# Reordering of the last pass of a two-convolution block: byte images kept on chip are consumed first, and the early weight scratch is split into its own tensors

A Trainium2 kernel in raw Bass, reviewed for correctness before it was run.

## The reference

~~~python
import numpy as np
import jax
import jax.numpy as jnp
def _softmax(x, axis=-1):
    return jax.nn.softmax(x, axis=axis)
def _gelu(x):
    return jax.nn.gelu(x, approximate=True)
def _silu(x):
    return jax.nn.silu(x)
def _sigmoid(x):
    return jax.nn.sigmoid(x)
def _layernorm(x, axis=-1, eps=1e-5):
    m = jnp.mean(x, axis=axis, keepdims=True)
    v = jnp.var(x, axis=axis, keepdims=True)
    return (x - m) / jnp.sqrt(v + eps)
def _scatter_add(tgt, idx, src, axis=0):
    return tgt.at[idx].add(src)
def _segment_sum(src, seg, n):
    return jax.ops.segment_sum(src, seg, n)
kernel_name = 'mk_conv_seq_d1_conv_nchw128_f72050'
def setup_inputs(seed: int = 0):
    np.random.seed(seed)
    _w = jnp.asarray
    def _rec_inputs():
        import jax
        import jax.numpy as jnp
        _gk = jax.random.key(seed)
        x = -0.0003957 + 1 * jax.random.normal(jax.random.fold_in(_gk, 1), (32, 128, 56, 56), jnp.float32)
        return x
    x = _rec_inputs()
    def _L0_conv_setup():
        import jax, jax.numpy as jnp
        import numpy as np
        WL_W = 8
        WL_A = 8
        EPS = 1e-05
        def _quant_ste(x, bits):
            n = float(2 ** (bits - 1) - 1)
            s = jnp.max(jnp.abs(x)) + 1e-12
            xq = jnp.round(x / s * n) / n * s
            return x + jax.lax.stop_gradient(xq - x)
        def _qconv(x, w):
            xq = _quant_ste(x, WL_A)
            wq = _quant_ste(w, WL_W)
            return jax.lax.conv_general_dilated(xq, wq, window_strides=(1, 1), padding=((1, 1), (1, 1)), dimension_numbers=('NCHW', 'OIHW', 'NCHW'))
        def _bn(x, gamma, beta):
            mean = jnp.mean(x, axis=(0, 2, 3), keepdims=True)
            var = jnp.var(x, axis=(0, 2, 3), keepdims=True)
            xn = (x - mean) * jax.lax.rsqrt(var + EPS)
            return xn * gamma[None, :, None, None] + beta[None, :, None, None]
        key = jax.random.key(seed)
        ks = jax.random.split(key, 3)
        B, C, H, W = (32, 128, 56, 56)
        return {'x': jax.random.normal(ks[0], (B, C, H, W), dtype=jnp.float32), 'w1': jax.random.normal(ks[1], (C, C, 3, 3), dtype=jnp.float32) * 0.05, 'gamma1': jnp.ones((C,), dtype=jnp.float32), 'beta1': jnp.zeros((C,), dtype=jnp.float32), 'w2': jax.random.normal(ks[2], (C, C, 3, 3), dtype=jnp.float32) * 0.05, 'gamma2': jnp.ones((C,), dtype=jnp.float32), 'beta2': jnp.zeros((C,), dtype=jnp.float32)}
    _L0_conv_all = _L0_conv_setup()
    _L0_conv_in = {k: v for k, v in _L0_conv_all.items() if k in ('w1', 'gamma1', 'beta1', 'w2', 'gamma2', 'beta2', )}
    del _L0_conv_all
    return {
        "x": x,
        "L0_conv_w1": _L0_conv_in["w1"],
        "L0_conv_gamma1": _L0_conv_in["gamma1"],
        "L0_conv_beta1": _L0_conv_in["beta1"],
        "L0_conv_w2": _L0_conv_in["w2"],
        "L0_conv_gamma2": _L0_conv_in["gamma2"],
        "L0_conv_beta2": _L0_conv_in["beta2"],
    }
def reference(x, L0_conv_w1, L0_conv_gamma1, L0_conv_beta1, L0_conv_w2, L0_conv_gamma2, L0_conv_beta2):
    import jax
    import jax.numpy as jnp
    def _L0_conv_ref(x, w1, gamma1, beta1, w2, gamma2, beta2):
        import jax, jax.numpy as jnp
        import numpy as np
        WL_W = 8
        WL_A = 8
        EPS = 1e-05
        def _quant_ste(x, bits):
            n = float(2 ** (bits - 1) - 1)
            s = jnp.max(jnp.abs(x)) + 1e-12
            xq = jnp.round(x / s * n) / n * s
            return x + jax.lax.stop_gradient(xq - x)
        def _qconv(x, w):
            xq = _quant_ste(x, WL_A)
            wq = _quant_ste(w, WL_W)
            return jax.lax.conv_general_dilated(xq, wq, window_strides=(1, 1), padding=((1, 1), (1, 1)), dimension_numbers=('NCHW', 'OIHW', 'NCHW'))
        def _bn(x, gamma, beta):
            mean = jnp.mean(x, axis=(0, 2, 3), keepdims=True)
            var = jnp.var(x, axis=(0, 2, 3), keepdims=True)
            xn = (x - mean) * jax.lax.rsqrt(var + EPS)
            return xn * gamma[None, :, None, None] + beta[None, :, None, None]
        identity = x
        out = _qconv(x, w1)
        out = _bn(out, gamma1, beta1)
        out = jax.nn.relu(out)
        out = _qconv(out, w2)
        out = _bn(out, gamma2, beta2)
        out = out + identity
        return jax.nn.relu(out)
    def _gn(v, G=32, eps=1e-5):
        B_, C_, H_, W_ = v.shape
        g = v.reshape(B_, G, C_ // G, H_, W_)
        m = jnp.mean(g, axis=(2, 3, 4), keepdims=True)
        s = jnp.var(g, axis=(2, 3, 4), keepdims=True)
        return ((g - m) / jnp.sqrt(s + eps)).reshape(v.shape)
    def _ln_c(v, eps=1e-6):
        m = jnp.mean(v, axis=1, keepdims=True)
        s = jnp.var(v, axis=1, keepdims=True)
        return (v - m) / jnp.sqrt(s + eps)
    def _ln_t(v, eps=1e-5):
        m = jnp.mean(v, axis=-1, keepdims=True)
        s = jnp.var(v, axis=-1, keepdims=True)
        return (v - m) / jnp.sqrt(s + eps)
    def _to_tokens(v):
        B_, C_, H_, W_ = v.shape
        return v.reshape(B_, C_, H_ * W_).transpose(0, 2, 1)
    def _from_tokens(t, like):
        B_, C_, H_, W_ = like.shape
        return t.transpose(0, 2, 1).reshape(B_, C_, H_, W_)
    x = _L0_conv_ref(x, L0_conv_w1, L0_conv_gamma1, L0_conv_beta1, L0_conv_w2, L0_conv_gamma2, L0_conv_beta2)
    return x
_drawn_inputs = setup_inputs
def setup_inputs(seed=0):
    import zlib
    import numpy as np
    out = dict(_drawn_inputs(seed))
    spreads = {'L0_conv_gamma1': (1.0, 0.2),
     'L0_conv_beta1': (0.0, 0.1),
     'L0_conv_gamma2': (1.0, 0.2),
     'L0_conv_beta2': (0.0, 0.1)}
    factors = {}
    for name, (base, spread) in spreads.items():
        noise = np.random.default_rng([zlib.crc32(name.encode()), seed]).standard_normal(out[name].shape)
        drawn = base * np.exp(spread * noise) if base else spread * noise
        out[name] = jnp.asarray(drawn.astype(out[name].dtype))
    for name, factor in factors.items():
        out[name] = (out[name] * factor).astype(out[name].dtype)
    return out
~~~

## The kernel before

This version passed the check below.

~~~python
from contextlib import ExitStack
import numpy as np
import concourse.bass as bass
from concourse import mybir
ALU = mybir.AluOpType
ACT = mybir.ActivationFunctionType
AX = mybir.AxisListType
F32 = mybir.dt.float32
BF16 = mybir.dt.bfloat16
U8 = mybir.dt.uint8
RMAX = bass.bass_isa.ReduceOp.max
P = 128
LEVELS = 127.0
MAGIC = 12582912.0
TINY = 1e-12
EPS = 1e-5
G = 8
XS = 4
ROWS = 8
def conv_bn_block(nc, x, w1, gamma1, beta1, w2, gamma2, beta2, out):
    B, C, H, W = x.shape
    assert C == P and w1.shape == (P, P, 3, 3) and B % 8 == 0 and H % ROWS == 0
    HW = H * W
    CH = H // ROWS
    CN = ROWS * W
    NG = B // G
    TAPS = 9
    HP, WP = H + 2, W + 2
    BD, AD = 6, 2
    PIECES = ((0, 2 * ROWS + 2), (2 * ROWS + 2, H))
    FIRST_CHUNK = (0, 2)
    TAP_ORDER = [(ky, kx) for ky in (1, 0, 2) for kx in range(3)]
    KEPT = NG - 1
    GB, GC = KEPT, 2 * KEPT
    KEEPERS = tuple(range(0, G, NG))
    AGAIN = tuple(j for j in range(G) if j not in KEEPERS)
    NK, NA = len(KEEPERS), len(AGAIN)
    assert NK * NG == G and NA * NG == KEPT * G and NA % 2 == 0
    assert NA <= G
    TAIL = 4
    TAILS = 2
    WARM_B, WARM_C = 9, 47
    PARTS = ((0, (CH + 1) // 2), ((CH + 1) // 2, CH))
    x_d = x.rearrange("b c h w -> c b (h w)")
    w1_d, w2_d = (w.rearrange("o c h w -> o (c h w)") for w in (w1, w2))
    out_d = out.rearrange("b c h w -> c b (h w)")
    y1_d = nc.dram_tensor("y1_spill", (P, B, HW), F32, kind="Internal").ap()
    z8_d = nc.dram_tensor("z8_spill", (P, KEPT * G, HW), U8, kind="Internal").ap()
    with ExitStack() as ctx:
        def sb(name, shape, dt):
            return ctx.enter_context(nc.sbuf_tensor(name, shape, dt))
        def sem(name):
            return ctx.enter_context(nc.semaphore(name))
        ring = sb("ring", [P, G, HW], F32)
        x_ring = sb("x_ring", [P, XS, HW], F32)
        quant = sb("quant", [P, 2, HP, WP], BF16)
        z8 = sb("z8", [P, 2, HW], U8)
        z8_kept = sb("z8_kept", [P, NA, HW], U8)
        early = sb("early", [P, 2 * P * TAPS * 3 // 2], F32)
        w_raw = early[:, 0:2 * P * TAPS].rearrange("p (n k) -> p n k", n=2)
        w_q = early[:, 2 * P * TAPS:3 * P * TAPS].bitcast(BF16).rearrange("p (n k) -> p n k", n=2)
        x_last = early[:, 0:HW]
        w_t = sb("w_t", [P, 2, TAPS, P], BF16)
        ident = sb("ident", [P, P], BF16)
        stats = sb("stats", [P, G, CH, BD], F32)
        found = sb("found", [P, G, 4], F32)
        moments = sb("moments", [P, B, 4], F32)
        last_max = sb("last_max", [P, CH], F32)
        triples = sb("triples", [P, B, 3], F32)
        total = sb("total", [P, AD], F32)
        x_found = sb("x_found", [P, G], F32)
        x_max = sb("x_max", [P, B - TAILS + TAILS * TAIL], F32)
        par = sb("par", [P, 4], F32)
        magic = sb("magic", [P, 1], F32)
        w_part = sb("w_part", [P, 2], F32)
        x_part = sb("x_part", [P, 1], F32)
        z_part = sb("z_part", [P, 1], F32)
        w_range = sb("w_range", [P, 2], F32)
        x_range = sb("x_range", [P, 1], F32)
        z_range = sb("z_range", [P, 1], F32)
        w_steps = sb("w_steps", [P, 2], F32)
        x_steps = sb("x_steps", [P, 1], F32)
        sink = sb("sink", [P, 1], F32)
        names = ("ge_zero", "sign1", "gamma1_abs", "unit", "unit2", "unit_gamma", "var_eps", "root", "r", "rr",
                 "scale1", "scale2", "minus_shift", "shift2", "top", "top_last", "z_unit", "z_scale", "z_bias")
        numbers = sb("numbers", [P, len(names)], F32)
        def v(name):
            k = names.index(name)
            return numbers[:, k:k + 1]
        spare = ctx.enter_context(nc.psum_tensor("spare", [P, 512], F32))
        bank = [ctx.enter_context(nc.psum_tensor(f"bank{c}", [P, 512], F32)) for c in range(CH)]
        loaded = [sem(f"loaded{j}") for j in range(G)]
        tail_loaded = [[sem(f"tail{m}_loaded{k}") for k in range(TAIL - 1)] + [loaded[G - TAILS + m]]
                       for m in range(TAILS)]
        x_loaded = [sem(f"x_loaded{j}") for j in range(XS)]
        stored = [sem(f"stored{j}") for j in range(G)]
        z8_stored = [sem(f"z8_stored{k}") for k in range(2)]
        z8_loaded = [sem(f"z8_loaded{k}") for k in range(2)]
        x_last_loaded = sem("x_last_loaded")
        w_loaded = sem("w_loaded")
        par_loaded = sem("par_loaded")
        ident_zero = sem("ident_zero")
        ident_ready = sem("ident_ready")
        const_ready = sem("const_ready")
        range_found = sem("range_found")
        part_max = sem("part_max")
        all_max = sem("all_max")
        w_rate = sem("w_rate")
        w_scaled = sem("w_scaled")
        w_rounded = sem("w_rounded")
        w_copied = sem("w_copied")
        rate_ready = sem("rate_ready")
        scaled = sem("scaled")
        q_ready = sem("q_ready")
        chunk_ready = sem("chunk_ready")
        evicted = sem("evicted")
        restored = sem("restored")
        z8_ready = sem("z8_ready")
        sum_done = sem("sum_done")
        relu_done = sem("relu_done")
        step = sem("step")
        var_ready = sem("var_ready")
        root = sem("root")
        aggregated = sem("aggregated")
        item_counted = sem("item_counted")
        kept = sem("kept")
        max_found = sem("max_found")
        block = ctx.enter_context(nc.Block())
        def inside(k):
            return quant[:, k, 1:H + 1, 1:W + 1]
        def bytes_of(k):
            return z8[:, k, :].rearrange("p (h w) -> p h w", w=W)
        def first_image(group):
            return (group % NG) * G
        def load_target(group):
            return (group + 1) * 16
        @block.sync
        def _(sp):
            def load(src, group, j):
                sp.dma_start(ring[:, j:j + 1, :],
                             src[:, bass.ds(first_image(group) + j, 1), :]).then_inc(loaded[j], 16)
            for j in range(G):
                load(x_d, 0, j)
            with sp.Fori(1, NG - 1) as i:
                for j in range(G):
                    sp.wait_ge(range_found, (i - 1) * G + j + 1)
                    load(x_d, i, j)
            for j in range(G - TAILS):
                sp.wait_ge(range_found, (NG - 2) * G + j + 1)
                load(x_d, NG - 1, j)
            for m in range(TAILS):
                j = G - TAILS + m
                sp.wait_ge(range_found, (NG - 2) * G + j + 1)
                for k in range(TAIL):
                    part = slice(k * HW // TAIL, (k + 1) * HW // TAIL)
                    sp.dma_start(ring[:, j, part], x_d[:, B - TAILS + m, part]).then_inc(tail_loaded[m][k], 16)
            with sp.Fori(0, KEPT) as i:
                for j in range(G):
                    item = i * G + j
                    sp.wait_ge(evicted, CH + (item + 1) * CH)
                    sp.dma_start(y1_d[:, bass.ds(first_image(GB + i) + j, 1), :],
                                 ring[:, j:j + 1, :]).then_inc(stored[j], 16)
                    sp.wait_ge(item_counted, item + 1)
                    sp.wait_ge(max_found, item + 1)
                    sp.wait_ge(stored[j], (i + 1) * 16)
                    load(x_d, GB + i + 1, j)
            def identity(i, j):
                image = (first_image(GC + KEPT) + i * NK + KEEPERS.index(j) if j in KEEPERS
                         else (first_image(GC) + i * NA + AGAIN.index(j)) % B)
                sp.dma_start(x_ring[:, j % XS:j % XS + 1, :],
                             x_d[:, bass.ds(image, 1), :]).then_inc(x_loaded[j % XS], 16)
            for j in range(XS):
                identity(0, j)
            sp.wait_ge(w_copied, 2)
            sp.dma_start(x_last, x_d[:, (first_image(GC) + NG * NA - 1) % B, :]).then_inc(x_last_loaded, 16)
            with sp.Fori(0, KEPT) as i:
                for j in range(G):
                    item = i * G + j
                    sp.wait_ge(q_ready, (B + item + 1) * len(PIECES))
                    load(y1_d, GC + i + 1, j)
            def turn(i, last):
                for j in range(G):
                    if j + XS < G - 1 or not last:
                        sp.wait_ge(stored[j], (KEPT + (i + 1) * len(PARTS)) * 16)
                        identity(i + (j + XS) // G, (j + XS) % G)
            with sp.Fori(0, NG - 1) as i:
                turn(i, False)
            turn(NG - 1, True)
            for j in range(G):
                sp.wait_ge(stored[j], (KEPT + NG * len(PARTS)) * 16)
        @block.gpsimd
        def _(pool):
            nc.gpsimd.memset(ident[:], 0.0).then_inc(ident_zero, 1)
            pool.wait_ge(ident_zero, 1)
            nc.gpsimd.affine_select(out=ident[:], in_=ident[:], compare_op=ALU.not_equal, fill=1.0, base=0,
                                    pattern=[[-1, P]], channel_multiplier=1).then_inc(ident_ready, 1)
            pool.wait_ge(part_max, 1)
            nc.gpsimd.partition_all_reduce(w_range[:], w_part[:], P, RMAX).then_inc(all_max, 1)
            pool.wait_ge(part_max, 2)
            nc.gpsimd.partition_all_reduce(x_range[:], x_part[:], P, RMAX).then_inc(all_max, 1)
            pool.wait_ge(part_max, 3)
            nc.gpsimd.partition_all_reduce(z_range[:], z_part[:], P, RMAX).then_inc(all_max, 1)
        @block.tensor
        def _(pe):
            pe.wait_ge(ident_ready, 1)
            for n in range(2):
                pe.wait_ge(w_rounded, n + 1)
                taps = w_q[:, n, :].rearrange("p (c t) -> p t c", t=TAPS)
                for t in range(TAPS):
                    turned = bank[2 * n + t // 8][:].bitcast(BF16)
                    mm = pe.transpose(turned[:, (t % 8) * P:(t % 8 + 1) * P], taps[:, t, :], ident[:])
                mm.then_inc(chunk_ready, 1)
            def convolve(n, first, items, input_ready, inputs_before):
                with pe.Fori(0, items // 2) as i:
                    for j in range(2):
                        item = first + i * 2 + j
                        for c in range(CH):
                            if c in FIRST_CHUNK:
                                piece = FIRST_CHUNK.index(c)
                                pe.wait_ge(input_ready, (inputs_before + i * 2 + j) * len(PIECES) + piece + 1)
                            pe.wait_ge(evicted, item * CH + c + 1)
                            for k, (ky, kx) in enumerate(TAP_ORDER):
                                lo = 1 if c == 0 and ky == 0 else 0
                                hi = ROWS - 1 if c == CH - 1 and ky == 2 else ROWS
                                row = c * ROWS + ky
                                mm = pe.matmul(bank[c][:, lo * W:hi * W], w_t[:, n, ky * 3 + kx, :],
                                               quant[:, j, row + lo:row + hi, kx:kx + W],
                                               start=(k == 0), stop=(k == TAPS - 1))
                            mm.then_inc(chunk_ready, 1)
            def warm_up(products):
                for _ in range(products):
                    pe.matmul(spare[:, 0:CN], w_t[:, 0, 0, :], w_t[:, 1, :, :].rearrange("p t o -> p (t o)")[:, 0:CN],
                              start=True, stop=True)
            pe.wait_ge(w_copied, 2)
            pe.wait_ge(part_max, 2)
            warm_up(WARM_B)
            convolve(0, 0, B, q_ready, 0)
            warm_up(WARM_C)
            convolve(1, B, B, q_ready, B)
            convolve(1, 2 * B, NA * NG, restored, 0)
        @block.scalar
        def _(act):
            act.dma_start(w_raw[:, 0, :], w1_d).then_inc(w_loaded, 16)
            act.dma_start(w_raw[:, 1, :], w2_d).then_inc(w_loaded, 16)
            for k, vec in enumerate((gamma1, beta1, gamma2, beta2)):
                act.dma_start(par[:, k:k + 1], vec.rearrange("(p o) -> p o", o=1)).then_inc(par_loaded, 16)
            act.wait_ge(w_rate, 1)
            nc.scalar.activation(sink[:], magic[:], ACT.Sqrt)
            for n in range(2):
                nc.scalar.activation(w_raw[:, n, :], w_raw[:, n, :], ACT.Identity, bias=magic[:],
                                     scale=w_steps[:, n:n + 1]).then_inc(w_scaled, 1)
            for n in range(2):
                act.wait_ge(chunk_ready, n + 1)
                nc.scalar.copy(w_t[:, n, 0:8, :], bank[2 * n][:].bitcast(BF16).rearrange("p (t o) -> p t o", o=P))
                last = nc.scalar.copy(w_t[:, n, 8, :], bank[2 * n + 1][:].bitcast(BF16)[:, 0:P])
                last.then_inc(w_copied, 1)
            act.wait_ge(w_copied, 2)
            nc.scalar.copy(sink[:], magic[:]).then_inc(evicted, CH)
            def z8_load(i, k):
                act.dma_start(z8[:, k % 2:k % 2 + 1, :],
                              z8_d[:, bass.ds(i * NA + k, 1), :]).then_inc(z8_loaded[k % 2], 16)
            def restore(i, k, on_chip=False, load_next=True):
                if on_chip:
                    source = z8_kept[:, k, :].rearrange("p (h w) -> p h w", w=W)
                else:
                    source = bytes_of(k % 2)
                    act.wait_ge(z8_loaded[k % 2], (i * (NA // 2) + k // 2 + 1) * 16)
                act.wait_ge(chunk_ready, 2 + (2 * B + i * NA + k - 1) * CH)
                for lo, hi in PIECES:
                    nc.scalar.copy(inside(k % 2)[:, lo:hi, :], source[:, lo:hi, :]).then_inc(restored, 1)
                if load_next:
                    act.wait_ge(restored, (i * NA + k + 1) * len(PIECES))
                    z8_load(i + (k + 2) // NA, (k + 2) % NA)
            def scale_item(n, group, j):
                act.wait_ge(loaded[j], load_target(group))
                for lo, hi in PIECES:
                    here = ring[:, j, lo * W:hi * W]
                    if n == 0:
                        op = nc.scalar.activation(here, here, ACT.Identity, bias=magic[:], scale=x_steps[:])
                    else:
                        op = nc.scalar.activation(here, here, ACT.Relu, bias=v("z_bias"), scale=v("z_scale"))
                    op.then_inc(scaled, 1)
            def turn(n, first_group, i, last, keep_bytes=False):
                for j in range(G):
                    if j + 1 < G:
                        scale_item(n, first_group + i, j + 1)
                    elif not last:
                        scale_item(n, first_group + i + 1, 0)
                    if n == 0:
                        item = i * G + j
                        for c in range(CH):
                            act.wait_ge(chunk_ready, 2 + item * CH + c + 1)
                            nc.scalar.copy(ring[:, j, c * CN:(c + 1) * CN], bank[c][:, 0:CN]).then_inc(evicted, 1)
                    elif not last:
                        item = i * G + j
                        act.wait_ge(q_ready, (B + item + 1) * len(PIECES))
                        if keep_bytes and j >= G - NA:
                            there = z8_kept[:, j - (G - NA), :].rearrange("p (h w) -> p h w", w=W)
                            nc.scalar.copy(there, inside(j % 2)).then_inc(z8_ready, 1)
                            continue
                        if j >= 2:
                            act.wait_ge(z8_stored[j % 2], (i * (G // 2) + j // 2) * 16)
                        nc.scalar.copy(bytes_of(j % 2), inside(j % 2)).then_inc(z8_ready, 1)
                        act.wait_ge(z8_ready, item + 1)
                        act.dma_start(z8_d[:, bass.ds(item, 1), :],
                                      z8[:, j % 2:j % 2 + 1, :]).then_inc(z8_stored[j % 2], 16)
                if n == 1 and not last:
                    for k in range(2):
                        act.wait_ge(z8_stored[k], ((i + 1) * (G // 2) - (NA // 2 if keep_bytes else 0)) * 16)
            for n, first_group in ((0, GB), (1, GC)):
                act.wait_ge(rate_ready, n + 1)
                scale_item(n, first_group, 0)
                with act.Fori(0, NG - 1 - n) as i:
                    turn(n, first_group, i, False)
                if n == 1:
                    turn(n, first_group, NG - 2, False, keep_bytes=True)
                turn(n, first_group, NG - 1, True)
                if n == 1:
                    z8_load(0, 0)
                    z8_load(0, 1)
                    restore(0, 0)
                act.wait_ge(var_ready, n + 1)
                nc.scalar.activation(v("root"), v("var_eps"), ACT.Sqrt).then_inc(root, 1)
            def finish(i, j, x_slot):
                for part, (lo, hi) in enumerate(PARTS):
                    if j in KEEPERS:
                        act.wait_ge(sum_done, (i * NK + KEEPERS.index(j)) * len(PARTS) + part + 1)
                    else:
                        act.wait_ge(evicted, CH + (2 * B + i * NA + AGAIN.index(j)) * CH + hi)
                    here = x_slot[:, lo * CN:hi * CN]
                    nc.scalar.activation(here, here, ACT.Relu, bias=v("shift2")).then_inc(relu_done, 1)
                    act.wait_ge(relu_done, (i * G + j) * len(PARTS) + part + 1)
                    act.dma_start(out_image(i, j, lo, hi), here.rearrange("p (o n) -> p o n", o=1)).then_inc(stored[j], 16)
            def out_image(i, j, lo, hi):
                image = (first_image(GC + KEPT) + i * NK + KEEPERS.index(j) if j in KEEPERS
                         else (first_image(GC) + i * NA + AGAIN.index(j)) % B)
                return out_d[:, bass.ds(image, 1), lo * CN:hi * CN]
            def last_pass_turn(i, turns_left):
                for j in range(G):
                    if j in AGAIN:
                        k = AGAIN.index(j) + 1
                        left = turns_left - k // NA
                        if left >= 0:
                            restore(i + k // NA, k % NA, on_chip=(left == 0),
                                    load_next=(left - (k % NA + 2) // NA > 0))
                    finish(i, j, x_last if turns_left == 0 and j == G - 1 else x_ring[:, j % XS, :])
            act.wait_ge(rate_ready, 3)
            with act.Fori(0, NG - 2) as i:
                last_pass_turn(i, 2)
            last_pass_turn(NG - 2, 1)
            last_pass_turn(NG - 1, 0)
        @block.vector
        def _(dve):
            links = [0]
            def link(op):
                links[0] += 1
                op.then_inc(step, 1)
                dve.wait_ge(step, links[0])
            nc.vector.memset(magic[:], MAGIC)
            nc.vector.memset(found[:], 1.0)
            link(nc.vector.memset(quant[:], 0.0))
            dve.wait_ge(w_loaded, 32)
            nc.vector.tensor_reduce(w_part[:], w_raw, AX.X, ALU.max,
                                    apply_absolute_value=True).then_inc(part_max, 1)
            dve.wait_ge(par_loaded, 64)
            link(nc.vector.tensor_scalar(v("ge_zero"), par[:, 0:1], 0.0, None, ALU.is_ge))
            link(nc.vector.tensor_scalar(v("sign1"), v("ge_zero"), 2.0, -1.0, ALU.mult, ALU.add))
            link(nc.vector.tensor_tensor(v("gamma1_abs"), par[:, 0:1], v("sign1"), ALU.mult))
            dve.wait_ge(all_max, 1)
            link(nc.vector.tensor_scalar(w_range[:], w_range[:], TINY, None, ALU.add))
            link(nc.vector.reciprocal(w_steps[:], w_range[:]))
            nc.vector.tensor_scalar(w_steps[:], w_steps[:], LEVELS, None, ALU.mult).then_inc(w_rate, 1)
            def x_ranges(lo, hi):
                with dve.Fori(lo, hi) as i:
                    for j in range(G):
                        dve.wait_ge(loaded[j], load_target(i))
                        nc.vector.tensor_reduce(x_found[:, j:j + 1], ring[:, j, :], AX.X, ALU.max,
                                                apply_absolute_value=True).then_inc(range_found, 1)
                    dve.wait_ge(range_found, (i + 1) * G)
                    nc.vector.tensor_copy(x_max[:, bass.ds(i * G, G)], x_found[:]).then_inc(kept, 1)
                    dve.wait_ge(kept, i + 1)
            x_ranges(0, 1)
            dve.wait_ge(w_scaled, 1)
            nc.vector.tensor_scalar(w_q[:, 0, :], w_raw[:, 0, :], MAGIC, v("sign1"),
                                    ALU.subtract, ALU.mult).then_inc(w_rounded, 1)
            dve.wait_ge(w_scaled, 2)
            nc.vector.tensor_scalar(w_q[:, 1, :], w_raw[:, 1, :], MAGIC, None,
                                    ALU.subtract).then_inc(w_rounded, 1)
            x_ranges(1, NG - 1)
            for j in range(G - TAILS):
                dve.wait_ge(loaded[j], load_target(NG - 1))
                nc.vector.tensor_reduce(x_found[:, j:j + 1], ring[:, j, :], AX.X, ALU.max,
                                        apply_absolute_value=True).then_inc(range_found, 1)
            dve.wait_ge(range_found, B - TAILS)
            nc.vector.tensor_copy(x_max[:, B - G:B - TAILS], x_found[:, 0:G - TAILS]).then_inc(kept, 1)
            for m in range(TAILS):
                for k in range(TAIL):
                    at = B - TAILS + m * TAIL + k
                    dve.wait_ge(tail_loaded[m][k], 16 if k < TAIL - 1 else load_target(NG - 1))
                    nc.vector.tensor_reduce(x_max[:, at:at + 1],
                                            ring[:, G - TAILS + m, k * HW // TAIL:(k + 1) * HW // TAIL],
                                            AX.X, ALU.max, apply_absolute_value=True).then_inc(range_found, 1)
            dve.wait_ge(kept, NG)
            dve.wait_ge(range_found, B - TAILS + TAILS * TAIL)
            nc.vector.tensor_reduce(x_part[:], x_max[:], AX.X, ALU.max).then_inc(part_max, 1)
            dve.wait_ge(all_max, 2)
            link(nc.vector.tensor_scalar(x_range[:], x_range[:], TINY, None, ALU.add))
            link(nc.vector.reciprocal(x_steps[:], x_range[:]))
            nc.vector.tensor_scalar(x_steps[:], x_steps[:], LEVELS, None, ALU.mult).then_inc(rate_ready, 1)
            def round_item(n, item, j, reuse=True):
                if reuse:
                    dve.wait_ge(chunk_ready, 2 + (item - 1) * CH)
                for k, (lo, hi) in enumerate(PIECES):
                    dve.wait_ge(scaled, item * len(PIECES) + k + 1)
                    here = ring[:, j, lo * W:hi * W].rearrange("p (h w) -> p h w", w=W)
                    there = inside(j % 2)[:, lo:hi, :]
                    if n == 0:
                        op = nc.vector.tensor_scalar(there, here, MAGIC, None, ALU.subtract)
                    else:
                        op = nc.vector.tensor_scalar(there, here, MAGIC, MAGIC, ALU.add, ALU.subtract)
                    op.then_inc(q_ready, 1)
            def aggregate(j):
                nc.vector.bn_aggr(found[:, j, 2:2 + AD],
                                  stats[:, j, :, :].rearrange("p c s -> p (c s)")).then_inc(aggregated, 1)
            def keep(n, i, lo, hi):
                nc.vector.tensor_copy(moments[:, bass.ds(i * G + lo, hi - lo), :],
                                      found[:, lo:hi, :]).then_inc(kept, 1)
            def turn(n, i, last):
                def counted(items):
                    if n == 0:
                        dve.wait_ge(item_counted, items)
                    else:
                        dve.wait_ge(evicted, CH + items * CH)
                for j in range(G):
                    item = n * B + i * G + j
                    if j > 0:
                        counted(item)
                    if j + 1 < G or not last:
                        if n == 1 and j > 0 and not last:
                            dve.wait_ge(z8_ready, i * G + j)
                        round_item(n, item + 1, (j + 1) % G)
                    if j > 0:
                        aggregate(j - 1)
                    by_chunk = n == 0 and last and j == G - 1
                    for c in range(CH):
                        in_slot = ring[:, j, c * CN:(c + 1) * CN]
                        if n == 0:
                            dve.wait_ge(evicted, CH + item * CH + c + 1)
                            op = nc.vector.bn_stats(stats[:, j, c, :], in_slot)
                            if by_chunk:
                                nc.vector.tensor_reduce(last_max[:, c:c + 1], in_slot, AX.X,
                                                        ALU.max).then_inc(max_found, 1)
                        else:
                            dve.wait_ge(chunk_ready, 2 + item * CH + c + 1)
                            op = nc.vector.bn_stats(stats[:, j, c, :], bank[c][:, 0:CN])
                            if last:
                                op = nc.vector.tensor_copy(in_slot, bank[c][:, 0:CN])
                            op.then_inc(evicted, 1)
                    if n == 0:
                        op.then_inc(item_counted, 1)
                        if not by_chunk:
                            nc.vector.tensor_reduce(found[:, j, 0:1], ring[:, j, :], AX.X,
                                                    ALU.max).then_inc(max_found, 1)
                if n == 1 and not last:
                    dve.wait_ge(z8_ready, (i + 1) * G)
                counted(n * B + (i + 1) * G)
                if n == 0:
                    dve.wait_ge(max_found, (i + 1) * G if not last else B - 1 + CH)
                dve.wait_ge(aggregated, n * B + (i + 1) * G - 1)
                keep(n, i, 0, G - 1)
                aggregate(G - 1)
                dve.wait_ge(aggregated, n * B + (i + 1) * G)
                keep(n, i, G - 1, G)
                dve.wait_ge(kept, NG + 2 * (n * NG + i + 1))
            def batch_norm(n, beta):
                dve.wait_ge(kept, NG + (n + 1) * 2 * NG)
                link(nc.vector.tensor_copy(triples[:], moments[:, :, 1:4]))
                link(nc.vector.bn_aggr(total[:], triples[:].rearrange("p b s -> p (b s)")))
                nc.vector.tensor_scalar(v("var_eps"), total[:, 1:2], v("unit2"), EPS,
                                        ALU.mult, ALU.add).then_inc(var_ready, 1)
                if n == 0:
                    link(nc.vector.tensor_reduce(v("top"), moments[:, 0:B - 1, 0], AX.X, ALU.max))
                    link(nc.vector.tensor_reduce(v("top_last"), last_max[:], AX.X, ALU.max))
                    link(nc.vector.tensor_tensor(v("top"), v("top"), v("top_last"), ALU.max))
                dve.wait_ge(root, n + 1)
                link(nc.vector.reciprocal(v("r"), v("root")))
                link(nc.vector.tensor_scalar(v("rr"), v("r"), v("r"), v("var_eps"), ALU.mult, ALU.mult))
                link(nc.vector.tensor_scalar(v("rr"), v("rr"), -0.5, 1.5, ALU.mult, ALU.add))
                link(nc.vector.tensor_scalar(v(f"scale{n + 1}"), v("r"), v("rr"), v("unit_gamma"),
                                             ALU.mult, ALU.mult))
                link(nc.vector.scalar_tensor_tensor(v("minus_shift"), total[:, 0:1], v(f"scale{n + 1}"), beta,
                                                    ALU.mult, ALU.subtract))
            def unit_of_sums(n, gamma, x_rng):
                link(nc.vector.tensor_scalar(v("unit"), x_rng, 1.0 / LEVELS, None, ALU.mult))
                link(nc.vector.tensor_scalar(v("unit"), v("unit"), w_range[:, n:n + 1], 1.0 / LEVELS,
                                             ALU.mult, ALU.mult))
                link(nc.vector.tensor_tensor(v("unit2"), v("unit"), v("unit"), ALU.mult))
                link(nc.vector.tensor_tensor(v("unit_gamma"), v("unit"), gamma, ALU.mult))
            for n in range(2):
                dve.wait_ge(rate_ready, n + 1)
                round_item(n, n * B, 0, reuse=(n == 1))
                if n == 0:
                    unit_of_sums(0, v("gamma1_abs"), x_range[:])
                else:
                    unit_of_sums(1, par[:, 2:3], z_range[:])
                with dve.Fori(0, NG - 1) as i:
                    turn(n, i, False)
                turn(n, NG - 1, True)
                if n == 0:
                    batch_norm(0, par[:, 1:2])
                    nc.vector.tensor_scalar(z_part[:], v("top"), v("scale1"), v("minus_shift"),
                                            ALU.mult, ALU.subtract).then_inc(part_max, 1)
                    dve.wait_ge(all_max, 3)
                    link(nc.vector.tensor_scalar(z_range[:], z_range[:], 0.0, TINY, ALU.max, ALU.add))
                    link(nc.vector.reciprocal(v("z_unit"), z_range[:]))
                    link(nc.vector.tensor_scalar(v("z_scale"), v("scale1"), v("z_unit"), LEVELS, ALU.mult, ALU.mult))
                    nc.vector.tensor_scalar(v("z_bias"), v("minus_shift"), v("z_unit"), -LEVELS,
                                            ALU.mult, ALU.mult).then_inc(rate_ready, 1)
            batch_norm(1, par[:, 3:4])
            nc.vector.tensor_scalar(v("shift2"), v("minus_shift"), -1.0, None, ALU.mult).then_inc(rate_ready, 1)
            def add_identity(i, j, last):
                if last and j == G - 1:
                    x_slot = x_last
                    dve.wait_ge(x_last_loaded, 16)
                else:
                    x_slot = x_ring[:, j % XS, :]
                    dve.wait_ge(x_loaded[j % XS], (i * (G // XS) + j // XS + 1) * 16)
                if j in KEEPERS:
                    k = KEEPERS.index(j)
                    for lo, hi in PARTS:
                        here = x_slot[:, lo * CN:hi * CN]
                        nc.vector.scalar_tensor_tensor(here, ring[:, i * NK + k, lo * CN:hi * CN], v("scale2"), here,
                                                       ALU.mult, ALU.add).then_inc(sum_done, 1)
                else:
                    item = 2 * B + i * NA + AGAIN.index(j)
                    for c in range(CH):
                        here = x_slot[:, c * CN:(c + 1) * CN]
                        dve.wait_ge(chunk_ready, 2 + item * CH + c + 1)
                        nc.vector.scalar_tensor_tensor(here, bank[c][:, 0:CN], v("scale2"), here,
                                                       ALU.mult, ALU.add).then_inc(evicted, 1)
            with dve.Fori(0, NG - 1) as i:
                for j in range(G):
                    add_identity(i, j, False)
            for j in range(G):
                add_identity(NG - 1, j, True)
def kernel(**inputs):
    import concourse.bacc as bacc
    from concourse.bass_utils import run_bass_kernel_spmd
    names = ["x", "L0_conv_w1", "L0_conv_gamma1", "L0_conv_beta1", "L0_conv_w2", "L0_conv_gamma2", "L0_conv_beta2"]
    nc = bacc.Bacc("TRN2", target_bir_lowering=False, num_devices=1)
    arrays, args = {}, []
    for name in names:
        a = np.ascontiguousarray(inputs[name])
        arrays[f"in_{name}"] = a
        args.append(nc.dram_tensor(f"in_{name}", a.shape, mybir.dt.from_np(a.dtype), kind="ExternalInput").ap())
    shape = arrays["in_x"].shape
    args.append(nc.dram_tensor("out_0", shape, F32, kind="ExternalOutput").ap())
    conv_bn_block(nc, *args)
    result = run_bass_kernel_spmd(nc, [arrays], core_ids=[0])
    return result.results[0]["out_0"]
~~~

## The change

The last pass of the second convolution now starts with the six quantized images that stay on chip in `z8_kept`. Recomputation can then begin without waiting for a load from `z8_d`, whose first two loads run underneath. Images spilled to DRAM follow in turns 1 to 3, so `image_of` and the load and wait arithmetic are rebased to `i - 1`. The separate `x_last` buffer and its semaphore go away, the last identity image returns to `x_ring`, and `w_raw` and `w_q` become plain tensors.

~~~diff
--- before.py
+++ after.py
@@ -55,12 +55,10 @@
         x_ring = sb("x_ring", [P, XS, HW], F32)
         quant = sb("quant", [P, 2, HP, WP], BF16)
         z8 = sb("z8", [P, 2, HW], U8)
         z8_kept = sb("z8_kept", [P, NA, HW], U8)
-        early = sb("early", [P, 2 * P * TAPS * 3 // 2], F32)
-        w_raw = early[:, 0:2 * P * TAPS].rearrange("p (n k) -> p n k", n=2)
-        w_q = early[:, 2 * P * TAPS:3 * P * TAPS].bitcast(BF16).rearrange("p (n k) -> p n k", n=2)
-        x_last = early[:, 0:HW]
+        w_raw = sb("w_raw", [P, 2, P * TAPS], F32)
+        w_q = sb("w_q", [P, 2, P * TAPS], BF16)
         w_t = sb("w_t", [P, 2, TAPS, P], BF16)
         ident = sb("ident", [P, P], BF16)
         stats = sb("stats", [P, G, CH, BD], F32)
         found = sb("found", [P, G, 4], F32)
@@ -95,9 +93,8 @@
         x_loaded = [sem(f"x_loaded{j}") for j in range(XS)]
         stored = [sem(f"stored{j}") for j in range(G)]
         z8_stored = [sem(f"z8_stored{k}") for k in range(2)]
         z8_loaded = [sem(f"z8_loaded{k}") for k in range(2)]
-        x_last_loaded = sem("x_last_loaded")
         w_loaded = sem("w_loaded")
         par_loaded = sem("par_loaded")
         ident_zero = sem("ident_zero")
         ident_ready = sem("ident_ready")
@@ -131,8 +128,13 @@
         def bytes_of(k):
             return z8[:, k, :].rearrange("p (h w) -> p h w", w=W)
         def first_image(group):
             return (group % NG) * G
+        def image_of(i, j, first):
+            if j in KEEPERS:
+                return first_image(GC + KEPT) + i * NK + KEEPERS.index(j)
+            back = KEPT * G - NA if first else (i - 1) * NA
+            return (first_image(GC) + back + AGAIN.index(j)) % B
         def load_target(group):
             return (group + 1) * 16
         @block.sync
         def _(sp):
@@ -163,30 +165,28 @@
                     sp.wait_ge(item_counted, item + 1)
                     sp.wait_ge(max_found, item + 1)
                     sp.wait_ge(stored[j], (i + 1) * 16)
                     load(x_d, GB + i + 1, j)
-            def identity(i, j):
-                image = (first_image(GC + KEPT) + i * NK + KEEPERS.index(j) if j in KEEPERS
-                         else (first_image(GC) + i * NA + AGAIN.index(j)) % B)
+            def identity(i, j, first=False):
+                image = image_of(i, j, first)
                 sp.dma_start(x_ring[:, j % XS:j % XS + 1, :],
                              x_d[:, bass.ds(image, 1), :]).then_inc(x_loaded[j % XS], 16)
             for j in range(XS):
-                identity(0, j)
-            sp.wait_ge(w_copied, 2)
-            sp.dma_start(x_last, x_d[:, (first_image(GC) + NG * NA - 1) % B, :]).then_inc(x_last_loaded, 16)
+                identity(0, j, first=True)
             with sp.Fori(0, KEPT) as i:
                 for j in range(G):
                     item = i * G + j
                     sp.wait_ge(q_ready, (B + item + 1) * len(PIECES))
                     load(y1_d, GC + i + 1, j)
-            def turn(i, last):
-                for j in range(G):
-                    if j + XS < G - 1 or not last:
+            def turn(i, first=False, last=False):
+                for j in range(G):
+                    if j + XS < G or not last:
                         sp.wait_ge(stored[j], (KEPT + (i + 1) * len(PARTS)) * 16)
-                        identity(i + (j + XS) // G, (j + XS) % G)
-            with sp.Fori(0, NG - 1) as i:
-                turn(i, False)
-            turn(NG - 1, True)
+                        identity(i + (j + XS) // G, (j + XS) % G, first=(first and j + XS < G))
+            turn(0, first=True)
+            with sp.Fori(1, NG - 1) as i:
+                turn(i)
+            turn(NG - 1, last=True)
             for j in range(G):
                 sp.wait_ge(stored[j], (KEPT + NG * len(PARTS)) * 16)
         @block.gpsimd
         def _(pool):
@@ -257,18 +257,20 @@
             act.wait_ge(w_copied, 2)
             nc.scalar.copy(sink[:], magic[:]).then_inc(evicted, CH)
             def z8_load(i, k):
                 act.dma_start(z8[:, k % 2:k % 2 + 1, :],
-                              z8_d[:, bass.ds(i * NA + k, 1), :]).then_inc(z8_loaded[k % 2], 16)
-            def restore(i, k, on_chip=False, load_next=True):
-                if on_chip:
-                    source = z8_kept[:, k, :].rearrange("p (h w) -> p h w", w=W)
-                else:
-                    source = bytes_of(k % 2)
-                    act.wait_ge(z8_loaded[k % 2], (i * (NA // 2) + k // 2 + 1) * 16)
+                              z8_d[:, bass.ds((i - 1) * NA + k, 1), :]).then_inc(z8_loaded[k % 2], 16)
+            def restore_kept(k):
+                act.wait_ge(chunk_ready, 2 + (2 * B + k - 1) * CH)
+                source = z8_kept[:, k, :].rearrange("p (h w) -> p h w", w=W)
+                for lo, hi in PIECES:
+                    nc.scalar.copy(inside(k % 2)[:, lo:hi, :], source[:, lo:hi, :]).then_inc(restored, 1)
+            def restore(i, k, load_next=True):
+                act.wait_ge(z8_loaded[k % 2], ((i - 1) * (NA // 2) + k // 2 + 1) * 16)
                 act.wait_ge(chunk_ready, 2 + (2 * B + i * NA + k - 1) * CH)
                 for lo, hi in PIECES:
-                    nc.scalar.copy(inside(k % 2)[:, lo:hi, :], source[:, lo:hi, :]).then_inc(restored, 1)
+                    nc.scalar.copy(inside(k % 2)[:, lo:hi, :],
+                                   bytes_of(k % 2)[:, lo:hi, :]).then_inc(restored, 1)
                 if load_next:
                     act.wait_ge(restored, (i * NA + k + 1) * len(PIECES))
                     z8_load(i + (k + 2) // NA, (k + 2) % NA)
             def scale_item(n, group, j):
@@ -315,41 +317,42 @@
                 if n == 1:
                     turn(n, first_group, NG - 2, False, keep_bytes=True)
                 turn(n, first_group, NG - 1, True)
                 if n == 1:
-                    z8_load(0, 0)
-                    z8_load(0, 1)
-                    restore(0, 0)
+                    z8_load(1, 0)
+                    z8_load(1, 1)
+                    restore_kept(0)
                 act.wait_ge(var_ready, n + 1)
                 nc.scalar.activation(v("root"), v("var_eps"), ACT.Sqrt).then_inc(root, 1)
-            def finish(i, j, x_slot):
+            def finish(i, j, first):
                 for part, (lo, hi) in enumerate(PARTS):
                     if j in KEEPERS:
                         act.wait_ge(sum_done, (i * NK + KEEPERS.index(j)) * len(PARTS) + part + 1)
                     else:
                         act.wait_ge(evicted, CH + (2 * B + i * NA + AGAIN.index(j)) * CH + hi)
-                    here = x_slot[:, lo * CN:hi * CN]
+                    here = x_ring[:, j % XS:j % XS + 1, lo * CN:hi * CN]
                     nc.scalar.activation(here, here, ACT.Relu, bias=v("shift2")).then_inc(relu_done, 1)
                     act.wait_ge(relu_done, (i * G + j) * len(PARTS) + part + 1)
-                    act.dma_start(out_image(i, j, lo, hi), here.rearrange("p (o n) -> p o n", o=1)).then_inc(stored[j], 16)
-            def out_image(i, j, lo, hi):
-                image = (first_image(GC + KEPT) + i * NK + KEEPERS.index(j) if j in KEEPERS
-                         else (first_image(GC) + i * NA + AGAIN.index(j)) % B)
+                    act.dma_start(out_image(i, j, first, lo, hi), here).then_inc(stored[j], 16)
+            def out_image(i, j, first, lo, hi):
+                image = image_of(i, j, first)
                 return out_d[:, bass.ds(image, 1), lo * CN:hi * CN]
-            def last_pass_turn(i, turns_left):
+            def last_pass_turn(i, first=False, last=False):
                 for j in range(G):
                     if j in AGAIN:
                         k = AGAIN.index(j) + 1
-                        left = turns_left - k // NA
-                        if left >= 0:
-                            restore(i + k // NA, k % NA, on_chip=(left == 0),
-                                    load_next=(left - (k % NA + 2) // NA > 0))
-                    finish(i, j, x_last if turns_left == 0 and j == G - 1 else x_ring[:, j % XS, :])
+                        if k < NA and first:
+                            restore_kept(k)
+                        elif k < NA:
+                            restore(i, k, load_next=(k + 2 < NA or not last))
+                        elif not last:
+                            restore(i + 1, 0)
+                    finish(i, j, first)
             act.wait_ge(rate_ready, 3)
-            with act.Fori(0, NG - 2) as i:
-                last_pass_turn(i, 2)
-            last_pass_turn(NG - 2, 1)
-            last_pass_turn(NG - 1, 0)
+            last_pass_turn(0, first=True)
+            with act.Fori(1, NG - 1) as i:
+                last_pass_turn(i)
+            last_pass_turn(NG - 1, last=True)
         @block.vector
         def _(dve):
             links = [0]
             def link(op):
@@ -359,9 +362,9 @@
             nc.vector.memset(magic[:], MAGIC)
             nc.vector.memset(found[:], 1.0)
             link(nc.vector.memset(quant[:], 0.0))
             dve.wait_ge(w_loaded, 32)
-            nc.vector.tensor_reduce(w_part[:], w_raw, AX.X, ALU.max,
+            nc.vector.tensor_reduce(w_part[:], w_raw[:], AX.X, ALU.max,
                                     apply_absolute_value=True).then_inc(part_max, 1)
             dve.wait_ge(par_loaded, 64)
             link(nc.vector.tensor_scalar(v("ge_zero"), par[:, 0:1], 0.0, None, ALU.is_ge))
             link(nc.vector.tensor_scalar(v("sign1"), v("ge_zero"), 2.0, -1.0, ALU.mult, ALU.add))
@@ -517,15 +520,11 @@
                     nc.vector.tensor_scalar(v("z_bias"), v("minus_shift"), v("z_unit"), -LEVELS,
                                             ALU.mult, ALU.mult).then_inc(rate_ready, 1)
             batch_norm(1, par[:, 3:4])
             nc.vector.tensor_scalar(v("shift2"), v("minus_shift"), -1.0, None, ALU.mult).then_inc(rate_ready, 1)
-            def add_identity(i, j, last):
-                if last and j == G - 1:
-                    x_slot = x_last
-                    dve.wait_ge(x_last_loaded, 16)
-                else:
-                    x_slot = x_ring[:, j % XS, :]
-                    dve.wait_ge(x_loaded[j % XS], (i * (G // XS) + j // XS + 1) * 16)
+            def add_identity(i, j):
+                x_slot = x_ring[:, j % XS, :]
+                dve.wait_ge(x_loaded[j % XS], (i * (G // XS) + j // XS + 1) * 16)
                 if j in KEEPERS:
                     k = KEEPERS.index(j)
                     for lo, hi in PARTS:
                         here = x_slot[:, lo * CN:hi * CN]
@@ -537,13 +536,13 @@
                         here = x_slot[:, c * CN:(c + 1) * CN]
                         dve.wait_ge(chunk_ready, 2 + item * CH + c + 1)
                         nc.vector.scalar_tensor_tensor(here, bank[c][:, 0:CN], v("scale2"), here,
                                                        ALU.mult, ALU.add).then_inc(evicted, 1)
-            with dve.Fori(0, NG - 1) as i:
-                for j in range(G):
-                    add_identity(i, j, False)
-            for j in range(G):
-                add_identity(NG - 1, j, True)
+            def last_turn(i):
+                for j in range(G):
+                    add_identity(i, j)
+            with dve.Fori(0, NG) as i:
+                last_turn(i)
 def kernel(**inputs):
     import concourse.bacc as bacc
     from concourse.bass_utils import run_bass_kernel_spmd
     names = ["x", "L0_conv_w1", "L0_conv_gamma1", "L0_conv_beta1", "L0_conv_w2", "L0_conv_gamma2", "L0_conv_beta2"]
~~~

## The check

The check is the build for the chip, then a run in the instruction-level simulator with its race detector on. The run must end, and the outputs must be finite and agree with the reference within bounds. The ways it can end:

A. it passes
B. a data race: two accesses to the same memory (SBUF, PSUM or DRAM) that nothing orders, a PSUM bank conflict among them
C. a semaphore race: a wait that different increments can meet, or an increment or clear that is not ordered with a wait and can change what the wait sees
D. deadlock or hang: instructions wait on each other for ever, whether the build finds the cycle, the simulator stops, or the run times out
E. NaN or inf turns up in an output or on the way
F. wrong values: finite, but they differ from the reference by more than the check allows
G. a read of memory that was never written or still holds another tile's data, or an access out of bounds
H. the build refuses the kernel: no space, an operand or instruction that the hardware rules do not allow, or a check of the builder such as low-precision accumulation
I. the chip stops the program with an error

## The review, before the run

Constants: B=32, NG=4, KEPT=3, KEEPERS=(0,4), AGAIN=(1,2,3,5,6,7), NK=2, NA=6, XS=4, CH=7.

**Image mapping.** `z8_kept[k]` holds items 18..23 of the second convolution, which are images 2..7. In turn 0, `back = 18` and `(16+18+idx) % 32` gives 2..7. In turn i, `z8_d` index `(i-1)*6+k` pairs with image `(16+(i-1)*6+idx) % 32`. That gives 16..21, 22..27, then 28..31, 0, 1. Keepers give 8..15. All 32 images are written once, and `identity` and `out_image` share the function.

**`z8_kept`, ACT write then ACT read.** This is the most delicate place, because the read moved from the last turn to just after the first pass. `restore_kept(0)` waits `chunk_ready` for `2 + 63*7`, so PE has finished item 62. PE needed `q_ready` for that item. DVE rounded it after `dve.wait_ge(z8_ready, (i + 1) * G)`, which is 24 in turn 2. All six kept copies are therefore complete, through DVE and PE, before the first read.

**`quant` slots.** `restore_kept(k)` waits for items up to 62+k. The previous user of slot k%2 is item 62+k. `restore(i, k)` uses the same formula with `i*NA`. PE waits on `restored` for 24 items of two pieces. ACT supplies 6 kept plus 18 loaded items.

**`z8` slots and `z8_loaded`.** Before `z8_load(1, 0)` the keep-bytes turn waits `z8_stored` at (12-3)*16 = 9*16 per parity. There are 4+4+1 stores per parity, so slots and DRAM data are settled. Parity-0 loads are (1,0),(1,2),(1,4),(2,0)…(3,4), matching `(i-1)*3 + k//2 + 1`. Parity 1 is alike. Reuse waits `restored >= (i*6+k+1)*2`. For (1,0) that is 14, which is 12 from the kept items plus 2. In the last turn, k=1..3 load (3,3),(3,4),(3,5) and k=4,5 load nothing. No load is missing or left over.

**`x_ring`.** Each slot is loaded in order (0,s),(0,s+4),(1,s)…(3,s+4), eight times. DVE waits for `i*2 + j//4 + 1`. A reload waits `stored[j]` at `(3 + 2(i+1))*16`, so both output parts have landed. The last turn loads j=4..7, now including slot 3 for j=7. In `turn(0, first=True)` the flag is dropped for j≥4, where the load already belongs to turn 1.

**Deadlock.** ACT still restores one item ahead of each `finish`. In turn 0 at j=7, `restore(1, 0)` needs item 68, hence eviction of item 67 into slot 1. That slot was reloaded after `finish(0, 1)`, which ACT has already issued. SP walks the slots in the same order. Nothing closes a cycle. The final SP waits ask for 11*16, and each `stored[j]` gets 3 spills plus 8 parts.

**Removed ordering.** `sp.wait_ge(w_copied, 2)` protected only `x_last` over the weight scratch. `x_ring` has no earlier user, and `w_raw` and `w_q` are no longer overlaid. No reference to `early`, `x_last` or `x_last_loaded` remains.

**Space and shapes.** 9216 + 4608 bytes equal the old 13824. The total is about 210.5 kB per partition, against roughly 208 KiB (212,992 bytes) usable by the Trainium skill's SBUF page. `finish` now uses a `[P,1,n]` view, which matches the output slice directly.

**Symbolic indices.** `(i - 1) * NA + k` in a DMA address is new, but i starts at 1 and the range is 0..17 in a tensor of 24. `i - 1` was already used in waits, and the modulo on expressions too. `ring[:, i*NK + k, …]` under `Fori(0, NG)` reaches index 7 of 8, since the end is exclusive.

**Numerics.** Arithmetic, rounding and statistics are unchanged. PSUM banks keep the same `evicted` and `chunk_ready` protocol.

The place that deserves the least trust is the early `restore_kept(0)`, which rests on a transitive chain. The symbolic index arithmetic comes next.

A 91%, B 3%, C 1%, D 1%, E 0.5%, F 1%, G 1%, H 1%, I 0.5%.

Forecast: A

## The result

The version passed the check.

## Why

B=32, NG=4, KEPT=3, NA=6, NK=2 and CH=7. The version before passed the same check, so the risk lies in what the change moved, rebased or removed. The slips below are worked from the code and were not run.

**`z8_kept`, written and read by ACT.** The second convolution's items are numbered 32 to 63, four turns of eight. Turn 2 copies slots j=2..7 into `z8_kept`, and each copy increments `z8_ready`, which reaches 24. DVE ends that turn with `dve.wait_ge(z8_ready, (i + 1) * G)`, which is 24 for i=2. Only after that does it round the later items of turn 3.

`restore_kept(0)` waits `chunk_ready` for 2+63*7, so items 0 to 62 are finished. Item 62 has turn 3, j=6, and its input came through DVE's rounding and `q_ready`. The writes thus precede the read through DVE and PE, though no direct wait stands between them. The wait on `z8_ready` inside the loop asks for 23 at most.

**`quant` slots.** Item 62 used slot 0 and item 63 slot 1. `restore_kept(k)` waits for items up to 62+k, the last user of slot k%2. `restore(i, k)` has the same form with `i * NA` added. In `restore_kept(0)`, a wait one item shorter would let ACT overwrite an input that PE still reads (not run).

**`z8_d` rows.** The spilled items are 8+8+2=18, rows 0 to 17, because the last six of turn 2 stay on chip. `(i - 1) * NA + k` for i=1..3 and k=0..5 spans exactly 0 to 17. Leaving `i * NA + k` would have reached rows 18 to 23, which nothing writes (not run).

**`z8_loaded` and `restored`.** Each parity gets three loads for each of i=1..3. The wait `((i - 1) * (NA // 2) + k // 2 + 1) * 16` starts at 16 and ends at 144, which is nine loads. The old factor `i` would have asked for 64 when one load had been issued, and ACT would have stood still (not run). The reuse wait keeps `i * NA`, because the kept items count in `restored`: 12 from them plus 2 gives 14 for (1,0). In the last turn, `load_next=(k + 2 < NA or not last)` loads for k=1,2,3 and stops.

**Images.** Kept items are images 2..7. With `first`, `back` is 18 and (16+18+idx)%32 gives 2..7. Later turns give 16..21, 22..27 and 28..31, 0, 1, and the keepers give 8..15. Loads and stores share `image_of`. In SP's turn 0, slots j=4..7 prefetch for turn 1, and `first=(first and j + XS < G)` drops the flag. Keeping it there would have added the wrong identity image (not run).

**`x_ring`.** Loads number 4+8+8+8+4=32, eight per slot, and the last DVE wait is (3*2+1+1)*16=128. A reload waits `(KEPT + (i + 1) * len(PARTS)) * 16` on `stored[j]`, the full total of three spills and both output parts so far.

**Split scratch.** `w_raw` and `w_q` take 9216+4608=13824 bytes per partition, the size of `early`. Only `x_last` overlaid them, so its wait on `w_copied` could go.

The pass does not show which waits are indispensable, nor how close the build came to its SBUF limit.

## On a chip

No run on a chip is shown, so the run time, and with it whether consuming the kept images first hides the `z8_d` loads, is open. The DMA waits touched by the change ask for full totals in multiples of 16, which by the DMA page of the Trainium skill is what landed data requires. That the chip's activation results match the simulator's rests on nothing shown.

## The review in hindsight

The forecast was right. The step that decided it was the transitive order for `z8_kept`: from ACT's copies through `z8_ready` at 24, DVE's rounding and PE's `chunk_ready` back to ACT. The review also counted `z8_loaded` by parity and noticed that the kept items belong in the `restored` count while they do not belong in the `z8_d` row or the `z8_loaded` count.

One bound was stated loosely. The review says "the range is 0..17 in a tensor of 24", which by itself only rules out an access out of bounds. The bound that matters is the set of written rows, and only 18 rows are ever stored. The review's own count of 4+4+1 stores per parity gives those 18, and the range fits them, so the conclusion stands.

The image check held because it followed both users of `image_of` and the prefetch in SP's first turn, where the load belongs to the next turn.

## What to carry to other kernels

When a change moves which items come first in a loop, rebase each counter on its own: here the spill row and the load semaphore lost one turn, while the count of restored items kept it. Check index ranges against the rows that were written as well as the tensor's size. Where a buffer is read earlier than before, follow the chain of waits from its last write to the new first read. In a prefetch that crosses a turn, check that a first-turn flag follows the item being loaded.
